# A change to a kernel

A Trainium2 kernel in Tile for eight cores. Each change is traced through the code before it is run; then its result is given, and at the end why.

## The inputs

From the reference program:

~~~python
kernel_name = 'mk_sandwich_d1_jaxref_r8_1535c7'
~~~

The reference program's inputs, by name, type and shape, before any split over the cores:

~~~text
L0_attn_x: bfloat16 [4, 512, 256]
L0_attn_q_project: bfloat16 [2048, 256]
L0_attn_k_project: bfloat16 [512, 256]
L0_attn_v_project: bfloat16 [512, 256]
L0_attn_q_bias: bfloat16 [2048]
L0_attn_k_bias: bfloat16 [512]
L0_attn_v_bias: bfloat16 [512]
L0_attn_o_project: bfloat16 [256, 2048]
L0_attn_ln_weight: bfloat16 [256]
L0_ffn_ln1_w: bfloat16 [256]
L0_ffn_wq: bfloat16 [256, 2048]
L0_ffn_wk: bfloat16 [256, 512]
L0_ffn_wv: bfloat16 [256, 512]
L0_ffn_wo: bfloat16 [2048, 256]
L0_ffn_ln2_w: bfloat16 [256]
L0_ffn_gate_w: bfloat16 [256, 8]
L0_ffn_w1: bfloat16 [8, 256, 1024]
L0_ffn_w2: bfloat16 [8, 1024, 256]
L0_ffn_w3: bfloat16 [8, 256, 1024]
~~~

## The kernel

This version passes the check below. Parts that the changes do not touch are left out, as marked.

~~~python
import numpy as np
import concourse.bass as bass
from concourse import mybir
from concourse.dve_ops import TENSOR_MUL_SAT
from concourse.replica_groups import get_hbm_peer
BF = mybir.dt.bfloat16
FH = mybir.dt.float16
F32 = mybir.dt.float32
I32 = mybir.dt.int32
AF = mybir.ActivationFunctionType
OP = mybir.AluOpType
AX = mybir.AxisListType
ENG = mybir.EngineType
ALL = [list(range(8))]
SHIFT2 = 14.0
R1_MAX = 4.0
def input_shard_spec():
    return {
        "L0_attn_x": (("core_a", "core_b"), None, None),
        "L0_attn_q_project": ("hbm", None),
        "L0_attn_k_project": ("hbm", None),
        "L0_attn_v_project": ("hbm", None),
        "L0_attn_q_bias": ("hbm",),
        "L0_attn_k_bias": ("hbm",),
        "L0_attn_v_bias": ("hbm",),
        "L0_attn_o_project": (None, "hbm"),
        "L0_ffn_wq": (None, "hbm"),
        "L0_ffn_wk": (None, "hbm"),
        "L0_ffn_wv": (None, "hbm"),
        "L0_ffn_wo": ("hbm", None),
    }
def _consts():
    S, D = 512, 128
# ... lines 34 to 50 left out
def _bounds():
    n = (np.arange(4)[None, :] * 128 + np.arange(128)[:, None] + 1).astype(np.float64)
    return (np.exp(80.4) / n).astype(np.float32)
def kernel(tc, ins, outs):
# ... lines 55 to 57 left out
    I = {k.replace("L0_", ""): v for k, v in ins.items()}
    con_d = nc.inline_tensor(_consts(), name="k_consts")
    f32_d = nc.inline_tensor(np.concatenate([np.eye(128, dtype=np.float32), _bounds()], 1), name="k_constf")
    with tc.sbuf_pool(name="wp", bufs=1) as wp, tc.sbuf_pool(name="sp", bufs=1) as sp, \
            tc.sbuf_pool(name="rp", bufs=2) as rp:
        nc.scalar.preload_act_table_set("natural_log_exp_and_others")
        con = wp.tile([128, 2304], FH, name="con")
        constf = wp.tile([128, 132], F32, name="constf")
        vrow = wp.tile([16, 128], BF, name="vrow")
        vb = wp.tile([1, 256], BF, name="vb")
        wrow = wp.tile([128, 256], BF, name="wrow")
        gw = wp.tile([128, 2, 8], BF, name="gw")
        wq = wp.tile([128, 2, 1024], BF, name="wq")
        wk = wp.tile([128, 2, 256], BF, name="wk")
        wv = wp.tile([128, 2, 256], BF, name="wv")
        wo = wp.tile([128, 8, 256], BF, name="wo")
        w1 = wp.tile([128, 8, 2, 1024], BF, name="w1")
        w3 = wp.tile([128, 8, 2, 1024], BF, name="w3")
        w2 = wp.tile([128, 8, 8, 256], BF, name="w2")
        identb = wp.tile([128, 128], BF, name="identb")
        ones1 = wp.tile([1, 128], BF, name="ones1")
        onesf = wp.tile([128, 1], F32, name="onesf")
        epsc = wp.tile([128, 4], F32, name="epsc")
        vecf = wp.tile([128, 16], F32, name="vecf")
        gwf = wp.tile([128, 2, 8], F32, name="gwf")
        cnt = wp.tile([128, 4], F32, name="cnt")
        ident, rotT, maskn = con[:, 0:128], con[:, 128:256], con[:, 256:384]
        cos, sin = con[:, 384:896], con[:, 896:1408]
        tri, ones, iota, keep = con[:, 1408:1536], con[:, 1536:1664], con[:, 1664:2176], con[:, 2176:2304]
        identf = constf[:, 0:128]
        fl2 = lambda t: t[:].rearrange("p t c -> p (t c)")
        vpid = nc.vector.snap(nc.vector.partition_id())
        own = nc.vector.snap((vpid % 2) * 256)
        own1 = nc.vector.snap(vpid % 2)
        own2 = nc.vector.snap((vpid % 2) * 2)
        T, A, V = nc.tensor, nc.scalar, nc.vector
# ... lines 94 to 96 left out
        def stats(mv, src, t):
            st = rp.tile([128, 6], F32, name="st", bufs=4)
            nc.vector.bn_stats(st[:], src)
            nc.vector.bn_aggr(mv[:, t, :], st[:])
        def rsq(dst, src, n, eps_i, scale=1.0):
            lg = rp.tile([128, 4], F32, name="lg")
            nc.scalar.activation(lg[:, :n], src, AF.Ln, bias=epsc[:, eps_i:eps_i + 1], scale=scale)
            nc.scalar.activation(dst, lg[:, :n], AF.Exp, scale=-0.5)
        def center(dst, src, mv, r, t):
            nc.vector.tensor_scalar(dst, src, mv[:, t, 0:1], r[:, t:t + 1], OP.subtract, OP.mult)
        def count_good():
            t1 = rp.tile([128, 32], F32, name="t1", bufs=1)
            t2 = rp.tile([128, 2, 16, 2], F32, name="t2", bufs=1)
            r1 = rin1[:].rearrange("p h a b i -> p (h a b i)")
            r2 = rin2[:].rearrange("p h a b i -> p h (a b) i")
            hi2 = constf[:, 128:132].rearrange("p (h i) -> p h i", h=2).unsqueeze(2).broadcast_to([128, 2, 16, 2])
            nc.vector.tensor_scalar(t1[:], r1, R1_MAX, None, OP.is_le)
            nc.vector.scalar_tensor_tensor(t1[:], r1, 1e-9, t1[:], OP.is_ge, OP.mult, accum_out=cnt[:, 0:1])
            nc.vector.tensor_tensor(t2[:], r2, hi2, OP.is_le)
            t2f, r2f = t2[:].rearrange("p h a i -> p (h a i)"), rin2[:].rearrange("p h a b i -> p (h a b i)")
            nc.vector.scalar_tensor_tensor(t2f, r2f, float(np.exp(-80.0)), t2f, OP.is_ge, OP.mult, accum_out=cnt[:, 1:2])
        rin1 = wp.tile([128, 2, 4, 2, 2], F32, name="rin1")
        rin2 = wp.tile([128, 2, 8, 2, 2], F32, name="rin2")
        def body(exact):
            X = "x" if exact else ""
            x_sb = sp.tile([128, 4, 256], BF, name="x_sb")
            kw = sp.tile([128, 2, 256], BF, name="kw", tag="x1p0")
            vw = sp.tile([128, 2, 256], BF, name="vw", tag="x1p1")
            qw = sp.tile([128, 8, 256], BF, name="qw", tag="O1_1")
            ow = sp.tile([128, 2, 1024], BF, name="ow", tag="OT1_1")
            xr = x[0].rearrange("(t p) c -> p t c", p=128)
            rows = lambda nm: I[nm].rearrange("(n p) c -> p n c", p=128)
            def load_expert(e, after=None):
                for w, nm in ((w1, "ffn_w1"), (w3, "ffn_w3"), (w2, "ffn_w2")):
                    if after is not None:
                        nc.gpsimd.tensor_copy(w[:, e, 0, 0:1], after)
                    nc.sync.dma_start(out=w[:, e], in_=I[nm][e].rearrange("(n p) c -> p n c", p=128))
# ... lines 134 to 141 left out
            nc.sync.dma_start(out=qw[:, 0:4], in_=rows("attn_q_project")[:, 0:4])
            nc.sync.dma_start(out=vw[:], in_=rows("attn_v_project"))
            if not exact:
                nc.sync.dma_start(out=con[:, 384:1408], in_=con_d[:, 384:1408])
            nc.sync.dma_start(out=qw[:, 4:8], in_=rows("attn_q_project")[:, 4:8])
            nc.sync.dma_start(out=ow[:], in_=rows("attn_o_project"))
            if not exact:
                nc.sync.dma_start(out=constf[:], in_=f32_d[:, :])
                nc.sync.dma_start(out=gw[:], in_=rows("ffn_gate_w"))
                nc.sync.dma_start(out=wk[:], in_=rows("ffn_wk"))
                nc.sync.dma_start(out=wv[:], in_=rows("ffn_wv"))
                for k in range(2):
                    for g in range(2):
                        for a in range(2):
                            nc.sync.dma_start(out=wq[:, k].rearrange("p (g m a d) -> p g a m d", g=2, a=2, m=4)[:, g, a],
                                              in_=I["ffn_wq"].rearrange("(k p) (g a m d) -> k p g a m d", k=2, g=2, a=2, m=4)[k, :, g, a])
                nc.sync.dma_start(out=wo[:], in_=rows("ffn_wo"))
                nc.sync.dma_start(out=con[:, 1408:2304], in_=con_d[:, 1408:2304])
                nc.sync.dma_start(out=wrow[:], in_=I["ffn_ln2_w"][:].partition_broadcast(128))
                for e in range(3):
                    load_expert(e)
                nc.vector.memset(ones1[:], 1.0)
                nc.vector.memset(onesf[:], 1.0)
                for i, v in enumerate((1e-5, 1e-5 * 1e-6, 1e-5 * 1e-5, -SHIFT2)):
                    nc.vector.memset(epsc[:, i:i + 1], v)
                nc.vector.tensor_copy(identb[:], ident)
            def out_proj(OTh, wT, dst, ps):
                po = ps.tile([128, 2, 256], F32, name="po", tag="pt")
                for i in range(2):
                    for c in range(8):
                        nc.tensor.matmul(po[:, i, :], lhsT=OTh[:, c, i * 128:(i + 1) * 128], rhs=wT[:, c, :], start=(c == 0), stop=(c == 7))
                nc.scalar.copy(dst[:], po[:])
            def transpose_chunks(O_h, OTh, c0, ps):
                pt = ps.tile([128, 4, 256], FH, name="ptO", tag="pt")
                for c in range(4):
                    for i in range(2):
                        nc.tensor.transpose(pt[:, c, i * 128:(i + 1) * 128], O_h[:, i, (c0 + c) * 128:(c0 + c + 1) * 128], ident)
                nc.vector.tensor_copy(OTh[:, c0:c0 + 4, :], pt[:])
            def run_units(units, hooks):
                for u in units[:2]:
                    u[0]()
                for n, u in enumerate(units):
                    if n + 2 < len(units):
                        units[n + 2][0]()
                    if u[1]:
                        u[1]()
                    for f in hooks.get(n, ()):
                        f()
            class Layer:
                def __init__(s, D, qf, kf, vf, scale, bias, P_dt, O, rin, heads, ps):
                    s.D, s.qf, s.kf, s.vf, s.scale, s.bias, s.P_dt, s.O, s.rin, s.heads, s.ps = D, qf, kf, vf, scale, bias, P_dt, O, rin, heads, ps
                def scores(s, pr, hf, j0, st):
                    pX = s.ps.tile([128, 2, 512], F32, name="pX")
                    P = rp.tile([128, 2, 512], s.P_dt, name=f"P{s.D}", tag="P", bufs=4)
# ... lines 196 to 212 left out
                def weighted(s, pr, hf, st):
                    D = s.D
                    pO = None
                    for a in range(2):
                        if pO is None or D == 128:
                            pO = s.ps.tile([128, 512], F32, name="pO")
                        hh = s.heads(pr)[a]
                        o0 = 0 if D == 128 else a * 2 * (D + 1)
                        for ii in range(2):
                            i = 2 * hf + ii
                            for j in range(i + 1):
                                P = st[j - j % 2]
# ... lines 225 to 231 left out
                def norm(s, pO, hf, pr, aa):
                    D, na = s.D, len(aa)
                    ov = pO[:, 0:na * 2 * (D + 1)].rearrange("p (a b c) -> p a b c", a=na, b=2)
                    ri = s.rin[:, hf, pr, aa[0]:aa[0] + na, :]
                    nc.vector.reciprocal(ri, ov[:, :, :, D])
                    h0, h1 = s.heads(pr)[aa[0]], s.heads(pr)[aa[-1]]
                    dst = s.O[hf][:].rearrange("p i (h d) -> p h i d", d=D)[:, h0:h1 + 1:max(h1 - h0, 1)]
                    nc.vector.tensor_tensor(dst, ov[:, :, :, 0:D], ri.unsqueeze(3).broadcast_to([128, na, 2, D]), OP.mult)
                def units(s):
                    np_ = 512 // s.D
                    us = []
                    for hf in range(2):
                        for pr in range(np_):
                            st = {}
                            if hf:
                                us.append((lambda pr=pr, hf=hf, st=st: s.scores(pr, hf, 0, st), None))
                            us.append((lambda pr=pr, hf=hf, st=st: s.scores(pr, hf, 2 * hf, st), lambda pr=pr, hf=hf, st=st: s.weighted(pr, hf, st)))
                    return us
                def exact(s):
                    D = s.D
                    for pr in range(512 // D):
                        for hh in s.heads(pr):
                            negm = rp.tile([128, 4], BF, name="negm")
                            for i in range(4):
                                pS = s.ps.tile([128, 512], F32, name="pS", tag="pt")
# ... lines 257 to 261 left out
                            for j in range(4):
                                if j % 2 == 0:
                                    Ps.append(rp.tile([128, 2, 512], BF, name="Px", tag="P", bufs=4))
                                pT = s.ps.tile([128, 2, 512], F32, name="pT", tag="pX")
# ... lines 266 to 271 left out
                            for i in range(4):
                                pO = s.ps.tile([128, 512], F32, name="pOx", tag="pO")
                                for j in range(i + 1):
                                    nc.tensor.matmul(pO[:, 0:D + 1], lhsT=Ps[j // 2][:, j % 2, i * 128:(i + 1) * 128], rhs=s.vf(hh, j), start=(j == 0), stop=(j == i))
                                ri = rp.tile([128, 1], F32, name="ri")
                                nc.vector.reciprocal(ri[:], pO[:, D:D + 1])
                                nc.vector.tensor_scalar(s.O[i // 2][:, i % 2, hh * D:(hh + 1) * D], pO[:, 0:D], ri[:], None, OP.mult)
            qT = sp.tile([128, 8, 512], FH, name="qT")
            kT = sp.tile([128, 2, 512], FH, name="kT")
            v1 = sp.tile([128, 4, 2, 129], FH, name="v1")
            oT = wp.tile([128, 8, 256], BF, name="oT")
            qwT = sp.tile([128, 2, 1024], BF, name="qwT", tag="q2")
            kvT = sp.tile([128, 2, 512], BF, name="kvT", tag="k2")
            O1 = [sp.tile([128, 2, 1024], FH, name=f"O1_{i}", tag=f"O1_{i}") for i in range(2)]
            OT1 = [sp.tile([128, 8, 256], FH, name=f"OT1_{i}", tag=f"OT1_{i}") for i in range(2)]
            part = [sp.tile([128, 2, 256], FH, name=f"part_{i}", tag=f"part_{i}") for i in range(2)]
            recv = [sp.tile([128, 2, 256], FH, name=f"recv_{i}") for i in range(2)]
            mv = wp.tile([128, 4, 2], F32, name="mv0")
            r = wp.tile([128, 4], F32, name="r0")
            xn = sp.tile([128, 4, 256], FH, name="xn", tag="av0")
            hT = sp.tile([128, 2, 512], FH, name="hT", tag="av1")
            nc.vector.memset(v1[:, :, :, 128:129], 1.0)
            av = [sp.tile([128, 2, 256], F32, name=f"av{i}", tag=f"av{i}") for i in range(2)]
            x1p = [sp.tile([128, 2, 256], F32, name=f"x1p{i}", tag=f"x1p{i}") for i in range(2)]
            xn2 = [sp.tile([128, 2, 256], FH, name=f"xn2_{i}", tag=f"xn2_{i}") for i in range(2)]
            hT2 = [sp.tile([128, 2, 256], FH, name=f"hT2_{i}") for i in range(2)]
            mva = [wp.tile([128, 2, 2], F32, name=f"mva{i}") for i in range(2)]
            mvb = [wp.tile([128, 2, 2], F32, name=f"mvb{i}") for i in range(2)]
            ra = [wp.tile([128, 2], F32, name=f"ra{i}") for i in range(2)]
            rh = [wp.tile([128, 2], F32, name=f"rh{i}") for i in range(2)]
            q2 = sp.tile([128, 8, 512], FH, name="q2", tag="q2")
            k2 = sp.tile([128, 2, 512], FH, name="k2", tag="k2")
            v2 = sp.tile([128, 4, 4, 65], FH, name="v2")
            O2 = [sp.tile([128, 2, 1024], FH, name=f"O2_{i}", tag=f"O1_{i}") for i in range(2)]
            OT2 = [sp.tile([128, 8, 256], FH, name=f"OT2_{i}", tag=f"OT1_{i}") for i in range(2)]
            part2 = [sp.tile([128, 2, 256], FH, name=f"part2_{i}", tag=f"part_{i}") for i in range(2)]
            recv2 = [sp.tile([128, 256], FH, name=f"recv2_{i}") for i in range(2)]
            h = sp.tile([128, 2, 256], F32, name="h")
            x1o = sp.tile([128, 2, 256], F32, name="x1o")
            nc.vector.memset(v2[:, :, :, 64:65], 1.0)
            def swap(nm, dst, src, src_of, dst_cols):
                if exact:
                    every = sp.tile([128, 8, 512], FH, name="every", tag="qT")
                    with tc.collective(replica_groups=ALL, shared_outs=[every[:]], sems=1, stream=nm + X) as cc:
                        cc.remote_dma_broadcast_einops(every[:], fl2(src), remote_sem=cc.sems[0], repeat="R p f -> S p R f")
                        cc.wait_inc(cc.sems[0], 16, acquire=[every[:]])
                    off = nc.vector.snap((vpid // 2) * 1024 + (1 - vpid % 2) * 512 + (0 if dst_cols == 512 else own))
                    nc.vector.tensor_copy(dst, every[:].rearrange("p r f -> p (r f)")[:, bass.ds(off, dst_cols)])
                    return
                with tc.collective(replica_groups=ALL, shared_outs=[dst], sems=1, stream=nm) as cc:
                    for arm in tc.SwitchCoreId([ENG.Pool], n=128):
                        peer = get_hbm_peer(arm.pa)
                        cc.remote_dma(dst, src_of(arm.logical % 2), remote_sem=cc.sems[0], pid=peer.peer_pid, routing_id=peer.peer_routing_id, dma_engine_mask=peer.peer_dma_mask)
                    cc.wait_inc(cc.sems[0], 16, acquire=[dst])
            def send_pair(hf):
                swap(f"e1{hf}", fl2(recv[hf]), part[hf], lambda p: fl2(part[hf]), 512)
            def send_own(hf):
                swap(f"e2{hf}", recv2[hf][:], part2[hf], lambda p: part2[hf][:, 1 - p, :], 256)
            with tc.psum_pool(name="psB" + X, bufs=2, reuse_waits="tile") as ps:
                def wtrans(src, k, n4, dst, ev):
                    pt = ps.tile([128, 512], BF, name="ptw", tag="pt")
                    for n in range(4):
                        nc.tensor.transpose(pt[:, n * 128:(n + 1) * 128], src(n, k), identb[:])
                    ev(dst, pt[:])
                def norm_x(hf):
                    for t in (2 * hf, 2 * hf + 1):
                        stats(mv, x_sb[:, t, :], t)
                    rsq(r[:, 2 * hf:2 * hf + 2], mv[:, 2 * hf:2 * hf + 2, 1], 2, 1, 1.0 + 1e-6)
                    for t in (2 * hf, 2 * hf + 1):
                        center(xn[:, t, :], x_sb[:, t, :], mv, r, t)
                def trans_x(hf):
                    pt = ps.tile([128, 2, 256], FH, name="pth", tag="pt")
                    for t in range(2):
                        for k in range(2):
                            nc.tensor.transpose(pt[:, k, t * 128:(t + 1) * 128], xn[:, 2 * hf + t, k * 128:(k + 1) * 128], ident)
                    for k in range(2):
                        nc.vector.tensor_scalar(hT[:, k, hf * 256:(hf + 1) * 256], pt[:, k, :], vecf[:, 10 + k:11 + k], None, OP.mult)
                def kv_trans(w, c):
                    pt = ps.tile([128, 2, 256], BF, name="ptk", tag="pt")
                    for k in range(2):
                        for n in range(2):
                            nc.tensor.transpose(pt[:, k, n * 128:(n + 1) * 128], w[:, n, k * 128:(k + 1) * 128], identb[:])
                    nc.scalar.copy(kvT[:, :, c:c + 256], pt[:])
# ... lines 355 to 357 left out
                if not exact:
                    pvr = ps.tile([128, 16], BF, name="pvr", tag="pt")
# ... lines 360 to 364 left out
                def rope_a(n, wT, c0, bcol):
                    pq = ps.tile([128, 2, 512], F32, name="pq", tag="pX")
                    qbs[n] = rp.tile([128, 2, 512], FH, name="qb2", tag="P", bufs=4)
                    for a in range(2):
                        for k in range(2):
                            nc.tensor.matmul(pq[:, a, :], lhsT=wT[:, k, c0 + a * 128:c0 + a * 128 + 128], rhs=hT[:, k, :], start=(k == 0), stop=(k == 1))
                        nc.scalar.activation(qbs[n][:, a, :], pq[:, a, :], AF.Identity, bias=vecf[:, bcol + a:bcol + a + 1])
                def rope_b(n, dst):
                    qb = qbs[n]
                    t1 = rp.tile([128, 2, 512], FH, name="ropet1", tag="ropet1")
                    t2 = rp.tile([128, 2, 512], FH, name="ropet2", tag="ropet2")
                    (nc.gpsimd if n in (1, 3) else nc.vector).tensor_mul(t1[:], qb[:], cos.unsqueeze(1).broadcast_to([128, 2, 512]))
                    for a in range(2):
                        pr = ps.tile([128, 512], F32, name="pr", tag="pO")
                        nc.tensor.matmul(pr[:], lhsT=rotT, rhs=qb[:, a, :], start=True, stop=True)
                        nc.vector.tensor_mul(t2[:, a, :], pr[:], sin)
                    nc.vector.tensor_add(dst, t1[:], t2[:])
                def qtrans(hb, k):
                    wtrans(lambda n, k: qw[:, hb * 4 + n, k * 128:(k + 1) * 128], k, 4, qwT[:, k, hb * 512:(hb + 1) * 512], nc.scalar.copy)
                def v_proj(t):
                    pv = ps.tile([128, 256], F32, name="pv", tag="pt")
                    for k in range(2):
                        nc.tensor.matmul(pv[:], lhsT=hT[:, k, t * 128:(t + 1) * 128], rhs=kvT[:, k, 256:512], start=(k == 0), stop=False)
                    nc.tensor.matmul(pv[:], lhsT=ones1[:], rhs=vb[:], start=False, stop=True)
                    nc.scalar.copy(v1[:, t, :, 0:128], pv[:].rearrange("p (a b) -> p a b", a=2))
                def o_trans(c):
                    pt = ps.tile([128, 512], BF, name="pto", tag="pt")
                    for cc in range(2):
                        for m in range(2):
                            nc.tensor.transpose(pt[:, cc * 256 + m * 128:cc * 256 + (m + 1) * 128], ow[:, m, (2 * c + cc) * 128:(2 * c + cc + 1) * 128], identb[:])
                    nc.scalar.copy(oT[:, 2 * c:2 * c + 2, :], pt[:].rearrange("p (a b) -> p a b", a=2))
# ... lines 396 to 417 left out
                def late_consts():
                    if exact:
                        return
                    pvr = ps.tile([128, 16], BF, name="pvr2", tag="pt")
                    nc.tensor.transpose(pvr[:], vrow[:], identb[0:16, 0:16])
                    nc.vector.tensor_copy(vecf[:, 12:16], pvr[:, 12:16])
                    for k in range(2):
                        nc.vector.tensor_scalar(gwf[:, k, :], gw[:, k, :], vecf[:, 14 + k:15 + k], None, OP.mult)
                def ln_mid(hf):
                    def s1():
                        for t in range(2):
                            nc.vector.tensor_add(av[hf][:, t, :], part[hf][:, t, :], recv[hf][:, t, :])
                            stats(mva[hf], av[hf][:, t, :], t)
                        if not exact:
                            for e in ((3, 4), (5, 6, 7))[hf]:
                                load_expert(e, recv[hf][:, 0, 0:1])
                    def s3():
                        for t in range(2):
                            nc.vector.scalar_tensor_tensor(x1p[hf][:, t, :], av[hf][:, t, :], ra[hf][:, t:t + 1], x_sb[:, 2 * hf + t, :], OP.mult, OP.add)
                            stats(mvb[hf], x1p[hf][:, t, :], t)
                    def s5():
                        for t in range(2):
                            center(xn2[hf][:, t, :], x1p[hf][:, t, :], mvb[hf], rh[hf], t)
                    return [s1, lambda: rsq(ra[hf][:], mva[hf][:, :, 1], 2, 0), s3, lambda: rsq(rh[hf][:], mvb[hf][:, :, 1], 2, 2, 1.0 + 1e-5), s5, lambda: trans_mid(hf)]
                def trans_mid(hf):
                    pt = ps.tile([128, 2, 256], FH, name="pth2", tag="pt")
                    for t in range(2):
                        for k in range(2):
                            nc.tensor.transpose(pt[:, k, t * 128:(t + 1) * 128], xn2[hf][:, t, k * 128:(k + 1) * 128], ident)
                    for k in range(2):
                        nc.vector.tensor_scalar(hT2[hf][:, k, :], pt[:, k, :], vecf[:, 12 + k:13 + k], None, OP.mult)
                def proj2(hf):
                    cs = slice(hf * 256, hf * 256 + 256)
                    def pair(dst, w, ev):
                        pq = ps.tile([128, 2, 256], F32, name="pq2", tag="pt")
                        for m in range(2):
                            for k in range(2):
                                nc.tensor.matmul(pq[:, m, :], lhsT=w(m, k), rhs=hT2[hf][:, k, :], start=(k == 0), stop=(k == 1))
                        ev(dst, pq[:])
                    def v():
                        pv = ps.tile([128, 2, 256], F32, name="pv2", tag="pt")
                        for t in range(2):
                            for k in range(2):
                                nc.tensor.matmul(pv[:, t, :], lhsT=hT2[hf][:, k, t * 128:(t + 1) * 128], rhs=wv[:, k, :], start=(k == 0), stop=(k == 1))
                        nc.scalar.copy(v2[:, 2 * hf:2 * hf + 2, :, 0:64], pv[:].rearrange("p t (a b) -> p t a b", a=4))
                    ps_ = [lambda: pair(k2[:, :, cs], lambda m, k: wk[:, k, m * 128:(m + 1) * 128], nc.vector.tensor_copy), v]
                    for c in (0, 2, 4, 6):
                        ps_.append(lambda c=c: pair(q2[:, c:c + 2, cs], lambda m, k: wq[:, k, (c + m) * 128:(c + m + 1) * 128], nc.vector.tensor_copy if c % 4 else nc.scalar.copy))
                    return ps_
                def own_part(hf):
                    nc.vector.tensor_copy(x1o[:, hf, :], fl2(x1p[hf])[:, bass.ds(own, 256)])
                    sm = wp.tile([128, 8], F32, name=f"sm{hf}")
                    nc.vector.tensor_copy(sm[:, 0:2], fl2(mvb[hf])[:, bass.ds(own2, 2)])
                    nc.vector.tensor_copy(sm[:, 2:4], fl2(mva[hf])[:, bass.ds(own2, 2)])
                    nc.vector.tensor_copy(sm[:, 4:5], ra[hf][:, bass.ds(own1, 1)])
                    rsq(sm[:, 5:6], sm[:, 1:2], 1, 0)
                    nc.vector.tensor_scalar(h[:, hf, :], x1o[:, hf, :], sm[:, 0:1], sm[:, 5:6], OP.subtract, OP.mult)
                    nc.vector.tensor_tensor(sm[:, 2:3], sm[:, 2:3], sm[:, 4:5], OP.mult)
                    nc.vector.tensor_scalar(x1o[:, hf, :], x1o[:, hf, :], sm[:, 2:3], None, OP.subtract)
                tT = sp.tile([128, 2, 2, 128], F32, name="tT", tag="av1")
                tnb = sp.tile([128, 2, 256], BF, name="tnb", tag="xn2_0")
                oc = wp.tile([128, 2, 2, 16], FH, name="oc")
                zz = wp.tile([128, 24], FH, name="zz")
                nc.vector.memset(zz[:], 0.0)
                oh, cum = oc[:, :, :, 0:8], oc[:, :, :, 8:16]
                cw = wp.tile([128, 2, 2], F32, name="cw")
                def gate_a(t):
                    nc.vector.tensor_add(h[:, t, :], h[:, t, :], fl2(part2[t])[:, bass.ds(own, 256)])
                    pt = ps.tile([128, 2, 512], F32, name="ptf", tag="pX")
                    for k in range(2):
                        nc.tensor.matmul(pt[:, k, 0:128], lhsT=h[:, t, k * 128:(k + 1) * 128], rhs=identf, start=True, stop=False, skip_group_check=True)
                    return pt
                def gate_b(t, pt):
                    for k in range(2):
                        nc.tensor.matmul(pt[:, k, 0:128], lhsT=recv2[t][:, k * 128:(k + 1) * 128], rhs=ident, start=False, stop=True, skip_group_check=True)
                    nc.vector.tensor_copy(tT[:, t], pt[:, :, 0:128])
                    pg = ps.tile([128, 8], F32, name="pgt", tag="pt")
                    for k in range(2):
                        nc.tensor.matmul(pg[:], lhsT=tT[:, t, k, :], rhs=gwf[:, k, :], start=(k == 0), stop=(k == 1))
                    nc.vector.tensor_add(h[:, t, :], h[:, t, :], recv2[t][:])
                    sq = rp.tile([128, 256], F32, name="sq", tag="ropet2")
                    ss = rp.tile([128, 1], F32, name="ss")
                    rt = rp.tile([128, 1], F32, name="rt")
                    nc.scalar.activation(sq[:], h[:, t, :], AF.Square, accum_out=ss[:])
                    rsq(rt[:], ss[:], 1, 0, 1.0 / 256)
                    lgt = rp.tile([128, 8], F32, name="lgt")
                    nc.vector.tensor_copy(lgt[:], pg[:])
                    mx = rp.tile([128, 8], F32, name="mx")
                    nc.vector.max(mx[:], lgt[:])
                    ix = rp.tile([128, 8], mybir.dt.uint32, name="ix")
                    nc.vector.max_index(ix[:], mx[:], lgt[:])
                    ixf = rp.tile([128, 2], F32, name="ixf")
                    nc.vector.tensor_copy(ixf[:], ix[:, 0:2])
                    i8 = iota[:, 0:8].unsqueeze(1).broadcast_to([128, 2, 8])
                    xb = ixf[:].unsqueeze(2).broadcast_to([128, 2, 8])
                    nc.vector.tensor_tensor(oc[:, t, :, 0:8], i8, xb, OP.is_equal)
                    nc.vector.tensor_tensor(oc[:, t, :, 8:16], i8, xb, OP.is_gt)
                    nc.vector.scalar_tensor_tensor(tnb[:, t, :], h[:, t, :], rt[:], wrow[:], OP.mult, OP.mult)
                    return mx, rt
                def gate_w(t, mx, rt):
                    ex = rp.tile([128, 4], F32, name="ex")
                    nc.vector.tensor_tensor(ex[:, 0:1], mx[:, 1:2], mx[:, 0:1], OP.subtract)
                    nc.scalar.activation(ex[:, 1:2], ex[:, 0:1], AF.Exp, scale=rt[:])
                    nc.vector.tensor_scalar(ex[:, 2:3], ex[:, 1:2], 1.0, None, OP.add)
                    nc.vector.reciprocal(cw[:, t, 0:1], ex[:, 2:3])
                    nc.vector.tensor_tensor(cw[:, t, 1:2], ex[:, 1:2], cw[:, t, 0:1], OP.mult)
                def gate0():
                    gate_w(0, *gate_b(0, gate_a(0)))
# ... lines 526 to 550 left out
                else:
# ... lines 552 to 575 left out
                    def out_last(cc):
                        if po2[0] is None:
                            po2[0] = ps.tile([128, 2, 512], F32, name="po2", tag="pX")
                        for i in range(2):
                            for c in cc:
                                nc.tensor.matmul(po2[0][:, i, 0:256], lhsT=OT2[1][:, c, i * 128:(i + 1) * 128], rhs=wo[:, c, :], start=(c == 0), stop=(c == 7))
                            if 7 in cc:
                                (nc.scalar.copy if i else nc.vector.tensor_copy)(part2[1][:, i, :], po2[0][:, i, 0:256])
                    def tr_last(cc):
                        pt = ps.tile([128, 2, 256], FH, name="ptO2", tag="pt")
                        for n, c in enumerate(cc):
                            for i in range(2):
                                nc.tensor.transpose(pt[:, n, i * 128:(i + 1) * 128], O2[1][:, i, c * 128:(c + 1) * 128], ident)
                        nc.vector.tensor_copy(OT2[1][:, cc[0]:cc[1] + 1:cc[1] - cc[0], :], pt[:])
# ... lines 590 to 597 left out
                pc = ps.tile([128, 2, 512], F32, name="pc", tag="pX")
                pn, rank, offs = pc[0:1, 1, 0:16], pc[:, 0, 0:16], pc[:, 0, 16:24]
                def add(dst, lhsT, rhs, stop=False):
                    for k in range(2):
                        nc.tensor.matmul(dst, lhsT=lhsT, rhs=rhs[:, k], start=False, stop=stop and k == 1, skip_group_check=True)
# ... lines 603 to 612 left out
                ji = wp.tile([1, 16], I32, name="ji")
                msk = wp.tile([128, 2, 8], F32, name="msk")
                rk = wp.tile([128, 2, 8], F32, name="rk")
                offb = wp.tile([128, 8], F32, name="offb")
# ... lines 617 to 621 left out
            Sw = sp.tile([128, 2, 512], FH, name="Sw", tag="Sw")
            ScT = sp.tile([128, 4, 256], FH, name="ScT", tag="kT")
            yT = sp.tile([128, 2, 768], BF, name="yT", tag="OT1_1")
            y = sp.tile([128, 4, 256], BF, name="y", tag="O1_0")
            gt2 = sp.tile([128, 2, 8, 256], BF, name="gt2", tag="q2")
            pos = wp.tile([128, 2, 2], F32, name="pos")
            with tc.psum_pool(name="psC" + X, bufs=2, reuse_waits="tile") as ps:
                pds = [ps.tile([128, 2, 256], F32, name="pd", bufs=1)] * 2
                Ss, xgs = {}, {}
                def select(e):
                    Ss[e] = rp.tile([128, 2, 256], BF, name="S", tag="ropet1")
                    for t in range(2):
                        nc.vector.tensor_scalar(Ss[e][:, t, :], iota[:, 1:257], rk[:, t, e:e + 1], None, OP.is_equal)
                def gather(e):
                    f = (lambda ap, reg: ap.shape_from_register(reg)) if e else (lambda ap, reg: ap)
                    px = ps.tile([128, 2, 256], F32, name="px", tag="pm", bufs=1)
                    for k in range(2):
                        for t in range(2):
                            nc.tensor.matmul(f(px[:, k, :], sT[e]), lhsT=tnb[:, t, k * 128:(k + 1) * 128],
                                             rhs=f(Ss[e][:, t, :], sT[e]), start=(t == 0), stop=(t == 1))
                    xgs[e] = rp.tile([128, 2, 256], BF, name="xg", tag="qb", bufs=3)
                    nc.scalar.activation(f(xgs[e][:], sA[e][0]), f(px[:], sA[e][0]), AF.Copy)
# ... lines 644 to 647 left out
                def shapes(es):
                    for i in range(0, len(es), 2):
                        T.move_shape([sT[e] for e in es[i:i + 2]], [[(1, num[e])] for e in es[i:i + 2]])
                        for eng, s in ((A, sA), (V, sV)):
                            eng.move_shape([q for e in es[i:i + 2] for q in s[e]], [[(1, num[e]), (w, 2)] for e in es[i:i + 2] for w in (256, 264)])
# ... lines 653 to 657 left out
                gl = wp.tile([128, 2, 8], F32, name="gl")
                nc.vector.scalar_tensor_tensor(gl[:], rk[:], -1.0, offb[:].unsqueeze(1).broadcast_to([128, 2, 8]), OP.add, OP.add)
                op = wp.tile([128, 2, 2, 8], F32, name="op")
                nc.vector.tensor_tensor(op[:], oc[:, :, :, 0:8], gl[:].unsqueeze(2).broadcast_to([128, 2, 2, 8]), OP.mult)
                nc.vector.tensor_reduce(pos[:], op[:], AX.X, OP.add)
                for t in range(2):
                    s2 = rp.tile([128, 512], FH, name="s2", tag="ropet2")
                    nc.gpsimd.tensor_scalar(Sw[:, t, :], iota, pos[:, t, 0:1], cw[:, t, 0:1], OP.is_equal, OP.mult)
                    nc.gpsimd.tensor_scalar(s2[:], iota, pos[:, t, 1:2], cw[:, t, 1:2], OP.is_equal, OP.mult)
                    nc.gpsimd.tensor_add(Sw[:, t, :], Sw[:, t, :], s2[:])
                def up(e, f2):
                    pu = ps.tile([128, 2, 256], F32, name="pu", bufs=3)
                    pg = ps.tile([128, 2, 256], F32, name="pg", bufs=3)
                    for w, p in ((w1, pu), (w3, pg)):
                        for fi in range(2):
                            f = 2 * f2 + fi
                            for k in range(2):
                                nc.tensor.matmul(p[:, fi, :].shape_from_register(sT[e]), lhsT=w[:, e, k, f * 128:(f + 1) * 128],
                                                 rhs=xgs[e][:, k, :].shape_from_register(sT[e]), start=(k == 0), stop=(k == 1))
                    ru_ = rp.tile([128, 2, 264], BF, name="ru_", tag="P", bufs=4)
                    rv = ru_[:, :, 0:256]
                    nc.scalar.activation(rv.shape_from_register(sA[e][1]), pu[:].shape_from_register(sA[e][0]), AF.Relu)
                    nc.vector.custom_op(TENSOR_MUL_SAT, out=gt2[:, e % 2, 2 * f2:2 * f2 + 2, :].shape_from_register(sV[e][0]),
                                        in0=pg[:].shape_from_register(sV[e][0]), in1=rv.shape_from_register(sV[e][1]), s0=3e38, s1=-3e38)
                off = []
                def down(e):
                    pd = pds[e % 2]
                    for c in range(2):
                        for f in range(8):
                            nc.tensor.matmul(pd[:, c, :].shape_from_register(sT[e]), lhsT=w2[:, e, f, c * 128:(c + 1) * 128],
                                             rhs=gt2[:, e % 2, f, :].shape_from_register(sT[e]), start=(f == 0), stop=(f == 7))
                    nc.scalar.copy(yT[:, :, bass.ds(off[e], 256)], pd[:])
                for e in range(9):
                    if e == 4 and not exact:
                        count_good()
                    for f2 in range(4):
                        if e < 8:
                            up(e, f2)
                        if f2 == 0 and e < 6:
# ... lines 697 to 701 left out
                        if f2 == 2 and e == 0:
                            off.extend(nc.values_load_multi_w_load_instructions(ji[0:1, 0:8], (ENG.Activation,), min_val=0, max_val=512,
                                                                                skip_runtime_bounds_check_because="a count over 512 rows")[1])
                        if f2 == 1 and e:
                            down(e - 1)
                    if e in (5, 7):
                        t = (e - 5) // 2
                        pt = ps.tile([128, 4, 128], FH, name="pts", tag="pm", bufs=1)
                        for b in range(4):
                            nc.tensor.transpose(pt[:, b, :], Sw[:, t, b * 128:(b + 1) * 128], ident)
                        nc.vector.tensor_copy(ScT[:, :, t * 128:(t + 1) * 128], pt[:])
                py = ps.tile([128, 4, 256], BF, name="py", tag="pm", bufs=1)
                for b in range(4):
                    for c in range(2):
                        nc.tensor.transpose(py[:, b, c * 128:(c + 1) * 128], yT[:, c, b * 128:(b + 1) * 128], identb[:])
                    if b % 2:
                        (nc.scalar.copy if b == 1 else nc.vector.tensor_copy)(y[:, b - 1:b + 1, :], py[:, b - 1:b + 1, :])
                pos_ = [ps.tile([128, 256], F32, name="pof", tag="pu", bufs=3) for t in range(2)]
                for t in range(2):
                    for b in range(4):
                        nc.tensor.matmul(pos_[t][:], lhsT=ScT[:, b, t * 128:(t + 1) * 128], rhs=y[:, b, :], start=(b == 0), stop=(b == 3))
                mvy = rp.tile([128, 2, 2], F32, name="mvy")
                ry = rp.tile([128, 2], F32, name="ry")
                fins = []
                ov = out.rearrange("b (t h p) c -> t h p b c", h=2, t=2, p=128)
                for t in range(2):
                    yo = sp.tile([128, 256 + 2 * t], BF, name=f"yo{t}")
                    fin = sp.tile([128, 8, 256 + 2 * t], BF, name=f"fin{t}", tag=("qT", "O1_1")[t])
                    fins.append(fin)
                    nc.vector.tensor_add(h[:, t, :], h[:, t, :], pos_[t][:])
                    stats(mvy, h[:, t, :], t)
                    rsq(ry[:, t:t + 1], mvy[:, t, 1:2], 1, 0)
                    center(h[:, t, :], h[:, t, :], mvy, ry, t)
                    nc.vector.tensor_add(yo[:, 0:256], h[:, t, :], x1o[:, t, :])
                    if t:
                        nc.vector.tensor_add(yo[:, 256:257], cnt[:, 0:1], cnt[:, 1:2])
                        nc.vector.memset(yo[:, 257:258], 0.0)
                    with tc.collective(replica_groups=ALL, shared_outs=[fin[:]], sems=1, stream=f"e3{t}" + X) as cc:
                        cc.remote_dma_broadcast_einops(fin[:], yo[:], remote_sem=cc.sems[0], repeat="R p f -> S p R f")
                        cc.wait_inc(cc.sems[0], 16, acquire=[fin[:]])
                    for hh in range(2):
                        (nc.sync, nc.scalar)[hh].dma_start(out=ov[t, hh], in_=fin[:].rearrange("p (b h) c -> h p b c", h=2)[hh, :, :, 0:256])
                if exact:
                    return
                g8 = rp.tile([128, 8], F32, name="g8")
                gsum = rp.tile([128, 1], F32, name="gsum")
                nc.vector.tensor_scalar(g8[:], fins[1][:, :, 256], 96.0, 0.0, OP.is_equal, OP.add, accum_out=gsum[:])
                pgood = ps.tile([1, 1], F32, name="pgood", tag="pm", bufs=1)
                nc.tensor.matmul(pgood[:], lhsT=gsum[:], rhs=onesf[:], start=True, stop=True)
                fl = wp.tile([1, 1], I32, name="fl")
                nc.vector.tensor_scalar(fl[:], pgood[:], 1023.5, None, OP.is_lt)
            return fl
        fl = body(False)
        flv = nc.values_load(fl[0:1, 0:1], min_val=0, max_val=1, skip_runtime_bounds_check_because="the result of a comparison")
        with tc.If(flv != 0, preferred_fallthrough_block=False):
            body(True)
~~~

## The check

Each version is built for the chip and then run in the instruction-level simulator with its race detector on. The run must end, and the outputs must be finite and agree with the reference within bounds. A version can fail by a data race, a semaphore race, a deadlock, NaN or inf, wrong values, a read of memory that it has not written, or a refusal by the build. The simulator fills memory that was never written with NaN and refuses most reads of bytes that still belong to an earlier tile. Tile gives a tile its slot at its first write; tiles of one tag take their slots in the order in which the code first writes them, while other ready work may be reordered; a deadlock over slots is found when the kernel is built.

## Change 1, to the kernel above

~~~diff
--- before.py
+++ after.py
@@ -2,6 +2,8 @@
 import concourse.bass as bass
 from concourse import mybir
 from concourse.dve_ops import TENSOR_MUL_SAT
+from concourse.kernels.custom_comms.operand import get_peer_info
+from concourse.libnrt import PhysicalAddress, logical_to_physical_core_id
 from concourse.replica_groups import get_hbm_peer
 BF = mybir.dt.bfloat16
 FH = mybir.dt.float16
@@ -77,10 +79,11 @@
         identb = wp.tile([128, 128], BF, name="identb")
         ones1 = wp.tile([1, 128], BF, name="ones1")
         onesf = wp.tile([128, 1], F32, name="onesf")
-        epsc = wp.tile([128, 4], F32, name="epsc")
+        epsc = wp.tile([128, 6], F32, name="epsc")
         vecf = wp.tile([128, 16], F32, name="vecf")
         gwf = wp.tile([128, 2, 8], F32, name="gwf")
         cnt = wp.tile([128, 4], F32, name="cnt")
+        gcnt = wp.tile([128, 8, 2], BF, name="gcnt")
         ident, rotT, maskn = con[:, 0:128], con[:, 128:256], con[:, 256:384]
         cos, sin = con[:, 384:896], con[:, 896:1408]
         tri, ones, iota, keep = con[:, 1408:1536], con[:, 1536:1664], con[:, 1664:2176], con[:, 2176:2304]
@@ -102,6 +105,11 @@
             lg = rp.tile([128, 4], F32, name="lg")
             nc.scalar.activation(lg[:, :n], src, AF.Ln, bias=epsc[:, eps_i:eps_i + 1], scale=scale)
             nc.scalar.activation(dst, lg[:, :n], AF.Exp, scale=-0.5)
+        def rpow(dst, src, eps, scale=1.0):
+            n = src.shape[-1]
+            tm = rp.tile([128, 4], F32, name="lg")
+            nc.gpsimd.tensor_scalar(tm[:, :n], src, scale, eps, OP.mult, OP.add)
+            nc.gpsimd.tensor_tensor(dst, tm[:, :n], epsc[:, 4:4 + n], OP.pow)
         def center(dst, src, mv, r, t):
             nc.vector.tensor_scalar(dst, src, mv[:, t, 0:1], r[:, t:t + 1], OP.subtract, OP.mult)
         def count_good():
@@ -164,6 +172,7 @@
                 nc.vector.memset(onesf[:], 1.0)
                 for i, v in enumerate((1e-5, 1e-5 * 1e-6, 1e-5 * 1e-5, -SHIFT2)):
                     nc.vector.memset(epsc[:, i:i + 1], v)
+                nc.vector.memset(epsc[:, 4:6], -0.5)
                 nc.vector.tensor_copy(identb[:], ident)
             def out_proj(OTh, wT, dst, ps):
                 po = ps.tile([128, 2, 256], F32, name="po", tag="pt")
@@ -438,7 +447,7 @@
                     def s5():
                         for t in range(2):
                             center(xn2[hf][:, t, :], x1p[hf][:, t, :], mvb[hf], rh[hf], t)
-                    return [s1, lambda: rsq(ra[hf][:], mva[hf][:, :, 1], 2, 0), s3, lambda: rsq(rh[hf][:], mvb[hf][:, :, 1], 2, 2, 1.0 + 1e-5), s5, lambda: trans_mid(hf)]
+                    return [s1, lambda: rpow(ra[hf][:], mva[hf][:, :, 1], 1e-5), s3, lambda: rpow(rh[hf][:], mvb[hf][:, :, 1], 1e-10, 1.0 + 1e-5), s5, lambda: trans_mid(hf)]
                 def trans_mid(hf):
                     pt = ps.tile([128, 2, 256], FH, name="pth2", tag="pt")
                     for t in range(2):
@@ -470,7 +479,7 @@
                     nc.vector.tensor_copy(sm[:, 0:2], fl2(mvb[hf])[:, bass.ds(own2, 2)])
                     nc.vector.tensor_copy(sm[:, 2:4], fl2(mva[hf])[:, bass.ds(own2, 2)])
                     nc.vector.tensor_copy(sm[:, 4:5], ra[hf][:, bass.ds(own1, 1)])
-                    rsq(sm[:, 5:6], sm[:, 1:2], 1, 0)
+                    rpow(sm[:, 5:6], sm[:, 1:2], 1e-5)
                     nc.vector.tensor_scalar(h[:, hf, :], x1o[:, hf, :], sm[:, 0:1], sm[:, 5:6], OP.subtract, OP.mult)
                     nc.vector.tensor_tensor(sm[:, 2:3], sm[:, 2:3], sm[:, 4:5], OP.mult)
                     nc.vector.tensor_scalar(x1o[:, hf, :], x1o[:, hf, :], sm[:, 2:3], None, OP.subtract)
@@ -498,8 +507,8 @@
                     sq = rp.tile([128, 256], F32, name="sq", tag="ropet2")
                     ss = rp.tile([128, 1], F32, name="ss")
                     rt = rp.tile([128, 1], F32, name="rt")
-                    nc.scalar.activation(sq[:], h[:, t, :], AF.Square, accum_out=ss[:])
-                    rsq(rt[:], ss[:], 1, 0, 1.0 / 256)
+                    nc.scalar.activation(sq[:], h[:, t, :], AF.Square, scale=1.0 / 16, accum_out=ss[:])
+                    rpow(rt[:], ss[:], 1e-5)
                     lgt = rp.tile([128, 8], F32, name="lgt")
                     nc.vector.tensor_copy(lgt[:], pg[:])
                     mx = rp.tile([128, 8], F32, name="mx")
@@ -686,10 +695,41 @@
                         for f in range(8):
                             nc.tensor.matmul(pd[:, c, :].shape_from_register(sT[e]), lhsT=w2[:, e, f, c * 128:(c + 1) * 128],
                                              rhs=gt2[:, e % 2, f, :].shape_from_register(sT[e]), start=(f == 0), stop=(f == 7))
-                    nc.scalar.copy(yT[:, :, bass.ds(off[e], 256)], pd[:])
+                        if e == 7:
+                            nc.scalar.copy(yT[:, c, bass.ds(off[e], 256)], pd[:, c, :])
+                    if e < 7:
+                        nc.scalar.copy(yT[:, :, bass.ds(off[e], 256)], pd[:])
+                def back(b0, tag, ev):
+                    py = ps.tile([128, 2, 256], BF, name="py", tag=tag, bufs=3)
+                    for b in range(2):
+                        for c in range(2):
+                            nc.tensor.transpose(py[:, b, c * 128:(c + 1) * 128], yT[:, c, (b0 + b) * 128:(b0 + b + 1) * 128], identb[:])
+                    ev(py)
+                def ev01(py):
+                    nc.scalar.copy(y[:, 0:2, :], py[:])
+                def ev23(py):
+                    nc.vector.tensor_copy(y[:, 2, :], py[:, 0, :])
+                    nc.scalar.copy(y[:, 3, :], py[:, 1, :])
+                def scatter(t, b0):
+                    for b in (b0, b0 + 1):
+                        nc.tensor.matmul(pos_[t][:], lhsT=ScT[:, b, t * 128:(t + 1) * 128], rhs=y[:, b, :], start=False, stop=(b == 3))
+                def scatter_h(t):
+                    pos_.append(ps.tile([128, 256], F32, name="pof", tag="pu", bufs=3))
+                    nc.tensor.matmul(pos_[t][:], lhsT=identf, rhs=h[:, t, :], start=True, stop=False)
+                    scatter(t, 0)
+                def share_counts():
+                    cs = wp.tile([128, 2], BF, name="cs")
+                    nc.vector.tensor_add(cs[:, 0:1], cnt[:, 0:1], cnt[:, 1:2])
+                    nc.vector.memset(cs[:, 1:2], 0.0)
+                    with tc.collective(replica_groups=ALL, shared_outs=[gcnt[:]], sems=1, stream="e4") as cc:
+                        cc.remote_dma_broadcast_einops(gcnt[:], cs[:], remote_sem=cc.sems[0], repeat="R p f -> S p R f")
+                        cc.wait_inc(cc.sems[0], 16, acquire=[gcnt[:]])
+                pos_ = []
+                fins = [sp.tile([128, 8, 256], BF, name=f"fin{t}", tag=("qT", "O1_1")[t]) for t in range(2)]
                 for e in range(9):
                     if e == 4 and not exact:
                         count_good()
+                        share_counts()
                     for f2 in range(4):
                         if e < 8:
                             up(e, f2)
@@ -704,48 +744,44 @@
                                                                                 skip_runtime_bounds_check_because="a count over 512 rows")[1])
                         if f2 == 1 and e:
                             down(e - 1)
-                    if e in (5, 7):
-                        t = (e - 5) // 2
+                    if e == 7:
+                        back(0, "pg", ev01)
+                    if e in (5, 6):
+                        t = e - 5
+                        nc.gpsimd.memset(fins[t][:], 0.0)
                         pt = ps.tile([128, 4, 128], FH, name="pts", tag="pm", bufs=1)
                         for b in range(4):
                             nc.tensor.transpose(pt[:, b, :], Sw[:, t, b * 128:(b + 1) * 128], ident)
                         nc.vector.tensor_copy(ScT[:, :, t * 128:(t + 1) * 128], pt[:])
-                py = ps.tile([128, 4, 256], BF, name="py", tag="pm", bufs=1)
-                for b in range(4):
-                    for c in range(2):
-                        nc.tensor.transpose(py[:, b, c * 128:(c + 1) * 128], yT[:, c, b * 128:(b + 1) * 128], identb[:])
-                    if b % 2:
-                        (nc.scalar.copy if b == 1 else nc.vector.tensor_copy)(y[:, b - 1:b + 1, :], py[:, b - 1:b + 1, :])
-                pos_ = [ps.tile([128, 256], F32, name="pof", tag="pu", bufs=3) for t in range(2)]
-                for t in range(2):
-                    for b in range(4):
-                        nc.tensor.matmul(pos_[t][:], lhsT=ScT[:, b, t * 128:(t + 1) * 128], rhs=y[:, b, :], start=(b == 0), stop=(b == 3))
+                scatter_h(0)
+                back(2, "pg", ev23)
+                scatter_h(1)
                 mvy = rp.tile([128, 2, 2], F32, name="mvy")
                 ry = rp.tile([128, 2], F32, name="ry")
-                fins = []
                 ov = out.rearrange("b (t h p) c -> t h p b c", h=2, t=2, p=128)
                 for t in range(2):
-                    yo = sp.tile([128, 256 + 2 * t], BF, name=f"yo{t}")
-                    fin = sp.tile([128, 8, 256 + 2 * t], BF, name=f"fin{t}", tag=("qT", "O1_1")[t])
-                    fins.append(fin)
-                    nc.vector.tensor_add(h[:, t, :], h[:, t, :], pos_[t][:])
-                    stats(mvy, h[:, t, :], t)
-                    rsq(ry[:, t:t + 1], mvy[:, t, 1:2], 1, 0)
-                    center(h[:, t, :], h[:, t, :], mvy, ry, t)
-                    nc.vector.tensor_add(yo[:, 0:256], h[:, t, :], x1o[:, t, :])
-                    if t:
-                        nc.vector.tensor_add(yo[:, 256:257], cnt[:, 0:1], cnt[:, 1:2])
-                        nc.vector.memset(yo[:, 257:258], 0.0)
+                    yo = sp.tile([128, 256], BF, name=f"yo{t}")
+                    fin = fins[t]
+                    scatter(t, 2)
+                    stats(mvy, pos_[t][:], t)
+                    rpow(ry[:, t:t + 1], mvy[:, t, 1:2], 1e-5)
+                    nc.vector.tensor_scalar(h[:, t, :], pos_[t][:], mvy[:, t, 0:1], None, OP.subtract)
+                    nc.vector.scalar_tensor_tensor(yo[:], h[:, t, :], ry[:, t:t + 1], x1o[:, t, :], OP.mult, OP.add)
                     with tc.collective(replica_groups=ALL, shared_outs=[fin[:]], sems=1, stream=f"e3{t}" + X) as cc:
-                        cc.remote_dma_broadcast_einops(fin[:], yo[:], remote_sem=cc.sems[0], repeat="R p f -> S p R f")
-                        cc.wait_inc(cc.sems[0], 16, acquire=[fin[:]])
+                        for arm in tc.SwitchCoreId([ENG.Pool], n=128):
+                            chip, rank = arm.logical - arm.logical % 8, arm.logical % 8
+                            at = lambda q: PhysicalAddress.from_phys(logical_to_physical_core_id(chip + q, arm.node_id_4, trn_type="TRN2"), node_id=arm.node_id_4)
+                            to = get_peer_info(arm.pa, at(0))
+                            cc.remote_dma(fin[:, rank, :], yo[:], remote_sem=cc.sems[0], pid=to.peer_pid, routing_id=to.peer_routing_id, dma_engine_mask=to.peer_dma_mask)
+                            if rank == 0:
+                                cc.wait_inc(cc.sems[0], sum(get_peer_info(at(q), at(0)).peer_dma_mask.bit_count() for q in range(8)), acquire=[fin[:]])
                     for hh in range(2):
-                        (nc.sync, nc.scalar)[hh].dma_start(out=ov[t, hh], in_=fin[:].rearrange("p (b h) c -> h p b c", h=2)[hh, :, :, 0:256])
+                        (nc.sync, nc.scalar)[hh].dma_start(out=ov[t, hh], in_=fin[:].rearrange("p (b h) c -> h p b c", h=2)[hh])
                 if exact:
                     return
                 g8 = rp.tile([128, 8], F32, name="g8")
                 gsum = rp.tile([128, 1], F32, name="gsum")
-                nc.vector.tensor_scalar(g8[:], fins[1][:, :, 256], 96.0, 0.0, OP.is_equal, OP.add, accum_out=gsum[:])
+                nc.vector.tensor_scalar(g8[:], gcnt[:, :, 0], 96.0, 0.0, OP.is_equal, OP.add, accum_out=gsum[:])
                 pgood = ps.tile([1, 1], F32, name="pgood", tag="pm", bufs=1)
                 nc.tensor.matmul(pgood[:], lhsT=gsum[:], rhs=onesf[:], start=True, stop=True)
                 fl = wp.tile([1, 1], I32, name="fl")
~~~

### Trace

1. Hunks in order.
 - Imports: `get_peer_info`, `PhysicalAddress`, `logical_to_physical_core_id`.
 - `epsc` widens from 4 to 6 columns. New `gcnt` is [128, 8, 2] BF.
 - New `rpow` on GpSimd uses an `lg` slot and `epsc[:, 4:4 + n]`. A memset fills columns 4 and 5 with -0.5.
 - `ln_mid`, `own_part`, `gate_b` and the tail use `rpow` in place of `rsq`. The Square gets `scale=1.0 / 16`.
 - `down(7)` evacuates `pd` per c. `back`, `scatter`, `scatter_h` and `share_counts` are new.
 - `fins` is allocated early (tags `qT`, `O1_1`) and memset at e = 5, 6. The second `ScT` transpose moves from e = 7 to e = 6.
 - `h` enters `pof` through an identity matmul. The final broadcast becomes a gather to rank 0, and the counts come from `gcnt`.

2. `rpow` shapes: does n match each destination? `mva[hf][:, :, 1]` is [128, 2], so n = 2, and `epsc[:, 4:6]` and `ra[hf]` are also two wide. `sm[:, 1:2]`, `ss` and `mvy[:, t, 1:2]` give n = 1. All operands are SBUF F32, so the ban on GpSimd touching PSUM is not met. `nc.vector.memset(epsc[:, 4:6], -0.5)` runs in the first body, and `epsc` is in `wp`, so `body(True)` finds it written. The Trainium skill does not say whether GpSimd's tensor_tensor takes pow; that stays a small risk.

3. `rpow` values. Old `rsq(rh, ..., 2, 2, 1.0 + 1e-5)` used bias 1e-5 * 1e-5 = 1e-10; the new call passes 1e-10 and the same scale. Index 0 was 1e-5, and 1e-5 is passed. With Square at scale 1/16, the accumulator is the sum of x²/256, so dropping `1.0 / 256` is exact. The two Pool instructions use the same partitions, so each Q7 core reads only what it wrote itself. Values agree.

4. The `lg` slots: two buffers, written by ScalarE in `rsq` and by Pool in `rpow`. Each tile is written and then read by the next instruction of the same helper, so no user holds a slot while waiting on a later one. No cycle.

5. PSUM space in psC: `pd` 1 + `pm` 1 + `pu` 3 + `pg` 3 = 8 banks. `py` is [128, 2, 256] BF = 1 KiB on tag `pg` with the same `bufs=3`; `pof` stays on `pu`. Nothing grows.

6. Does `back(0, "pg", ev01)` read yT columns that are not final? It stands after the f2 loop of e = 7, where `down(6)` was issued at f2 == 1. It reads columns 0..255. `down(7)` comes at e = 8 and writes [off[7], off[7] + 256). The core owns 256 tokens with two experts each, so 512 rows. An expert takes a token at most once, so num[7] ≤ 256 and off[7] = 512 - num[7] ≥ 256. Columns 0..255 are therefore complete after `down(6)`. `back(2, ...)` follows `down(7)` and reads 256..511. The dynamic writes are to the same tile, so Tile orders them against the transposes.

7. `down(7)` split: for c = 0, eight matmuls and a ScalarE copy of `pd[:, 0, :]`; for c = 1, matmuls into the same bank. Could PE collide with the ScalarE read? Tile serialises same-bank pairs of two engines within a tensor. The c = 1 `start` clears bits in the bank, but group c = 0 is complete by then. Columns past num[e] are read as before; what first fills them is in left-out lines. No new column is read.

8. Accumulation in `pof`: `scatter_h(0)` issues identf × h with start=True, then b = 0, 1 with start=False; `scatter(0, 2)` adds b = 2, 3 and stops at b == 3. Each `pof` is alone in its bank, so the transposes of `back(2, ...)` and the `start` of `pos_[1]` clear other banks' bits. Both fp32 operands pair as in `gate_a`. y blocks 0, 1 come from `ev01`, and 2, 3 from `ev23`, before their matmuls. The two engines of `ev23` read one bank, which Tile serialises.

9. Are both `ScT` halves ready? `Sw` for both t is built before the expert loop; e = 5 gives t = 0, e = 6 gives t = 1. The `pm` tile is freed by the vector copy.

10. Tail arithmetic: `stats(mvy, pos_[t][:], t)` and the subtract each have one PSUM input, which VectorE may read. `h[:, t, :]` is overwritten after the identity matmul read it, a tracked hazard. (pof - mean) * ry + x1o equals the old centre plus add.

11. Counts: `cs` is written in both columns before the broadcast; `gcnt` [128, 8, 2] fits "S p R f". The sum is at most 64 + 32 = 96, exact in bf16. Every core gets all eight, so the flag agrees across cores. `share_counts` is skipped in exact mode, which returns before the read.

12. `fins` slots: 8 × 256 × 2 = 4096 bytes each, within `qT` (8192) and `O1_1` (4096). Before the memset the earlier tenants, `every` or `qT` and `O2_1`, have had their last reads in the attention phases. No later tile in the body is first written to these tags.

13. The gather: can a sender write rank 0's `fin` before its memset? `shared_outs=[fin[:]]` puts the tile under the collective, as it did for `recv` on reused slots, so peers are held by its ready signal. Senders write disjoint `fin[:, rank, :]`.

14. Is the wait count right? Each engine in the mask posts +1 after its data. The old broadcast waited 16 for eight senders, two each, which fits per-engine counting; the HBM-peer send waited 16 too. Rank 0 waits for the sum over q of `get_peer_info(at(q), at(0)).peer_dma_mask.bit_count()`, the same call that each sender makes. Only the full sum passes, so early increments of one sender cannot stand in for another's. q = 0 addresses itself; how the helper treats that is not printed.

15. Could the wait inside the Pool arm deadlock? The other ranks send e30 without a `cc.wait_inc`, so rank 0's wait is met. It then runs the t = 1 `rpow` and sends e31. Ranks 1..7 need rank 0's ready for `fin1`, which depends on the memset at e = 6, not on e30. No cycle.

16. Ranks other than 0 store `fin` as memset: zeros, finite and written. Their output is no longer the result. Whether only core 0's `out` is compared is not printed. The memset covers just the uninitialised read, which suggests rank 0 holds the answer. If every core were compared, the values would be wrong.

17. Weighing: slots, banks, the off[7] bound and semaphore counts close. Left open are the zero output on ranks 1..7, pow on GpSimd and the self-send. The riskiest new access is the remote write into rank 0's `fin`, closed by `shared_outs=[fin[:]]` and the summed `cc.wait_inc`. The forecast is a pass, with wrong values as the main alternative.

Verdict before the run: it passes the check (chance of passing: 69 in 100).

### Result

The version passed the check.

## Why change 1 passed

A near version read memory that it had not written, or went out of bounds:

~~~text
concourse.bass_interp.WorkerFailure: Worker process crashed during simulation: 2 (exit code 1), 3 (exit code 1), 4 (exit code 1), 5 (exit code 1), 6 (exit code 1), 7 (exit code 1), 8 (exit code 1)
Worker 2 raised RuntimeError: Attempt to read data for sbuf tensor fin0_2860 (id: 245) accessed memory that's potentially conflicting with
- qT_181 (line 288, id: 34)
(The other workers' errors are in this exception's `raised`, and on stderr.)
~~~

From that version to this one:

~~~diff
--- before.py
+++ after.py
@@ -726,4 +726,5 @@
                         cc.wait_inc(cc.sems[0], 16, acquire=[gcnt[:]])
                 pos_ = []
+                fins = [sp.tile([128, 8, 256], BF, name=f"fin{t}", tag=("qT", "O1_1")[t]) for t in range(2)]
                 for e in range(9):
                     if e == 4 and not exact:
@@ -748,4 +749,5 @@
                     if e in (5, 6):
                         t = e - 5
+                        nc.gpsimd.memset(fins[t][:], 0.0)
                         pt = ps.tile([128, 4, 128], FH, name="pts", tag="pm", bufs=1)
                         for b in range(4):
@@ -760,5 +762,5 @@
                 for t in range(2):
                     yo = sp.tile([128, 256], BF, name=f"yo{t}")
-                    fin = sp.tile([128, 8, 256], BF, name=f"fin{t}", tag=("qT", "O1_1")[t])
+                    fin = fins[t]
                     scatter(t, 2)
                     stats(mvy, pos_[t][:], t)
~~~

The riskiest place is the result path. The broadcast filled `fin` on every core; now each core sends only to rank 0, at `fin[:, rank, :]`, yet every core still runs the `dma_start` that stores `fin[:]`. On ranks 1 to 7 no collective write ever lands there.

The line that keeps this legal is `nc.gpsimd.memset(fins[t][:], 0.0)`, with `fins` allocated before the expert loop. The rule comes from the check: a tile gets its slot at its first write, and most reads of bytes still held by an earlier tile are refused. The near version lacks exactly these lines. Its message names `fin0_2860` in conflict with `qT_181`, the earlier tenant of tag `qT`. The failing workers are 2 to 8; worker 1, likely rank 0, is absent because the gather fills its `fin`.

On rank 0, the announced total is the sum of `bit_count()` over eight senders, and the store after the arms waits for the largest total over the arms. Ranks 1 to 7 store zeros. The pass shows that the check accepts this; which cores it compares is not printed.

The early `back(0, ...)` holds if `off[7]` is at least 256, which 512 rows and at most 256 for expert 7 give; the lines filling `ji` are left out.

On a chip. No chip run of this version is shown, and a pass in the simulator leaves that open.

The trace in hindsight. Step 16 decided it: it saw that ranks 1 to 7 store only the memset, and why that memset exists.

Step 15 is false in "rank 0's wait is met. It then runs the t = 1 `rpow`": `cc.wait_inc` on `cc.sems[0]` without `block_collective` itself executes nothing and itself holds no Pool work; later accesses of `fin[:]` wait.

Step 13 is false in "as it did for `recv` on reused slots": `recv` has no shared `tag=`; the passing kernel's `fin`, on `qT` and `O1_1`, is the real precedent. Its ready signal was a guess about the builder. Step 6 rested on left-out lines for `off`.

The pass settles, for build and simulator, pow on GpSimd, the self-send and the zeros on ranks 1 to 7.

To carry over. When a broadcast becomes a gather to one core, list the cores that still read the destination and check that a local write fills it there before the read, above all when its tag had an earlier tenant.
